# A change to a kernel

A Trainium2 kernel in raw Bass for eight cores. Each change is traced through the code before it is run; then its result is given, and at the end why.

## The inputs

The reference program's inputs, by name, type and shape, before any split over the cores:

~~~text
x: float32 [1, 1024, 128]
ctx_1024: float32 [1, 6404, 128]
g_xattn: float32 [2]
g_ffn: float32 [2]
L0_xattn_Wq: float32 [128, 128]
L0_xattn_Wk: float32 [128, 128]
L0_xattn_Wv: float32 [128, 128]
L0_xattn_gru_wih: float32 [384, 128]
L0_xattn_gru_whh: float32 [384, 128]
L0_xattn_gru_bih: float32 [384]
L0_xattn_gru_bhh: float32 [384]
L0_xattn_slot_norm_w: float32 [128]
L0_xattn_input_norm_w: float32 [128]
L0_ffn_centroids: float32 [64, 128]
L0_ffn_expert_biases: float32 [64]
L0_ffn_Ws_up: float32 [128, 64]
L0_ffn_Ws_down: float32 [64, 128]
L0_ffn_W_up: float32 [64, 128, 64]
L0_ffn_W_down: float32 [64, 64, 128]
L1_xattn_Wq: float32 [128, 1024]
L1_xattn_Wkv: float32 [128, 2048]
L1_xattn_Wo: float32 [1024, 128]
L1_xattn_ln_g: float32 [128]
L1_xattn_ln_b: float32 [128]
L1_ffn_w_router: float32 [128, 8]
L1_ffn_w_gating: float32 [128, 8]
L1_ffn_w_gate: float32 [8, 128, 512]
L1_ffn_w_up: float32 [8, 128, 512]
L1_ffn_w_down: float32 [8, 512, 128]
~~~

## The kernel

This version passes the check below. Parts that the changes do not touch are left out, as marked.

~~~python
import math
import concourse.bass as bass
from concourse import mybir
from contextlib import ExitStack
FP32 = mybir.dt.float32
BF16 = mybir.dt.bfloat16
FP16 = mybir.dt.float16
ALU = mybir.AluOpType
ACT = mybir.ActivationFunctionType
AX = mybir.AxisListType
NCORES = 8
P = 128
D = 128
T = 1024
TT = T // P
# ... lines 16 to 19 left out
UT = -(-M // P)
# ... lines 21 to 27 left out
LIFT = 12 * math.log(2.0)
VAL_SCALE = float(2 ** 20)
# ... lines 30 to 39 left out
def half(h):
    return slice(512 * h, 512 * h + 512)
# ... lines 42 to 46 left out
class Chain:
    def __init__(self, eng, sem, base=0):
        self.eng, self.sem, self.n = eng, sem, base
    def __call__(self, ins):
        self.n = self.n + 1
        ins.then_inc(self.sem, 1)
        self.eng.wait_ge(self.sem, self.n)
class Core:
# ... lines 55 to 58 left out
    def sem(self, name):
        return self.ctx.enter_context(self.nc.semaphore(name))
def build(nc, a, out):
    with ExitStack() as stack:
# ... lines 63 to 77 left out
        k.zbias_neg = k.sb("gru_z_bias_less", [P, 1])
# ... lines 79 to 87 left out
        k.norm_sems = [k.sem(f"own_norm_{n}") for n in ("root", "row", "turned", "ready", "dve")]
        k.ps = stack.enter_context(nc.psum_tensor("ps", [P, 8, 512], FP32))
        k.ld_x, k.ld_small, k.ld_slot_w, k.ld_w0, k.ld_join = (k.sem(f"ld_{n}") for n in ("x", "small", "slot_w", "w0", "join"))
        with ExitStack() as l0:
            k.slots = k.sb("slots_t", [P, T], FP32, l0)
# ... lines 93 to 96 left out
            k.pth = k.sb("ctx_rms_t_hi", [P, UT * P], FP16, l0)
            k.ptl = k.sb("ctx_rms_t_lo", [P, UT * P], FP16, l0)
            k.wqk = k.sb("slot_wqk", [P, D], FP32, l0)
            k.wvi = k.sb("slot_wvi", [P, 3 * D], FP32, l0)
            q = SlotQueries(k, l0)
            with ExitStack() as pro:
                prologue(k, pro, a, q)
            with ExitStack() as at:
                slot_attention(k, at, q)
        with ExitStack() as rest:
            k.w1 = k.sb("ffn1_w", [P, CH1, 3 * P], FP32, rest)
            k.ld_w1 = k.sem("ld_w1")
            with ExitStack() as f0:
                first_ffn(k, f0, a)
            with ExitStack() as a1:
                cross_attention(k, a1)
            with ExitStack() as f1:
                second_ffn(k, f1, out)
CHUNKS = [(0, 8), (8, 20), (20, 36), (36, UT)]
R = 4
class SlotQueries:
    def __init__(self, k, scope):
        self.k = k
        self.qh, self.ql = (k.sb(n, [P, T], FP16, scope) for n in ("slot_qh", "slot_ql"))
        self.e = k.sb("slot_exps", [P, R, T], FP32, scope)
# ... lines 122 to 138 stand in the diff
            act.activation(self.t[1][:, half(h)], self.k.ps[:, ss_banks[h], :], ACT.Ln, bias=self.k.eps6[:, :]).then_inc(self.log, 1)
            act.wait_ge(self.log, 2 * it + h - 1)
            act.activation(self.t[2][:, half(h)], self.t[1][:, half(h)], ACT.Exp, scale=-0.5).then_inc(self.root, 1)
    def scale(self, dve, it, h, q_bank):
        n = 2 * it + h - 1
        dve.wait_ge(self.root, n)
        dve.wait_ge(self.q_ps, n)
        dve.scalar_tensor_tensor(out=self.t[3][:, half(h)], in0=self.k.ps[:, q_bank, :], scalar=self.k.win_s[:, :],
                                 in1=self.t[2][:, half(h)], op0=ALU.mult, op1=ALU.mult).then_inc(self.scaled, 1)
    def highs(self, act, it):
        for h in range(2):
            act.wait_ge(self.scaled, 2 * it + h - 1)
            act.activation(self.qh[:, half(h)], self.t[3][:, half(h)], ACT.Copy).then_inc(self.high, 1)
    def lows(self, dve, it):
        for h in range(2):
            dve.wait_ge(self.high, 2 * it + h - 1)
            dve.tensor_tensor(self.ql[:, half(h)], self.t[3][:, half(h)], self.qh[:, half(h)], ALU.subtract).then_inc(self.low, 1)
def prologue(k, scope, a, q):
    nc, ps = k.nc, k.ps
    w = k.slot_w
    wq, wk, wv = (w[:, D * n:D * n + D] for n in range(3))
    wih = w[:, 3 * D:6 * D]
    wqv_t = k.sb("slot_wqv_t", [P, 2 * D], FP32, scope)
    x_st = k.sb("n0_stats", [P, TT, 6], FP32, scope)
    x_mv = k.sb("n0_mv", [P, TT, 2], FP32, scope)
# ... lines 164 to 170 left out
    root = k.sb("ctx_roots", [P, 2, UT], FP32, scope)
# ... lines 172 to 179 left out
    k.ld_ctx = [k.sem(f"ld_ctx{c}") for c in range(len(CHUNKS))]
    consts, ident_ready, x_stats, x_aggr, x_root, x_scaled, x_ready, x_turned, ms_ready, xr_scaled, xr_ready, xr_turned, xr_copied, q_ps, q_high, d_ch, p_ch = (
        k.sem(n) for n in ("consts", "ident", "x_stats", "x_aggr", "x_root", "x_scaled", "x_ready", "x_turned", "ms_ready", "xr_scaled", "xr_ready", "xr_turned", "xr_copied",
                         "pro_q_ps", "pro_q_high", "pro_dve", "pro_pool"))
    w_turned, wt_ready, w_ps, w_copied = (k.sem(f"sw_{n}") for n in ("turned", "wt", "ps", "copied"))
    stats_done, aggr_done, mask_ready, msq_ready, roots_done, scaled, p_act, p_pool, p_turned, pth_done, ptl_done = (
        k.sem(f"c_{n}") for n in ("stats", "aggr", "mask", "msq", "roots", "scaled", "p_act", "p_pool", "turned", "pth", "ptl"))
    win_ready = k.sem("win_ready")
    vo_ps, vo_done, qk_ps, qk_done, sum_ps, sum_done, bias_ready = (
        k.sem(f"join_{n}") for n in ("vo_ps", "vo", "qk_ps", "qk", "sum_ps", "sum", "bias"))
    groups = [[(g, min(g + GT, hi)) for g in range(lo, hi, GT)] for lo, hi in CHUNKS]
    flat = [g for chunk in groups for g in chunk]
    first = [sum(len(g) for g in groups[:c]) for c in range(len(CHUNKS) + 1)]
# ... lines 193 to 203 left out
    with nc.Block() as block:
# ... lines 205 to 220 left out
        def _(pool):
# ... lines 222 to 229 left out
            for c, (lo, hi) in enumerate(CHUNKS):
                pool.wait_ge(scaled, c + 1)
# ... lines 232 to 234 left out
                if c == 0:
                    pool.wait_ge(xr_scaled, 1)
                    for i in range(TT):
                        pool.tensor_scalar(xr[:, i, :], k.x[:, i, :], x_rs[:, 1, i:i + 1], x_rs[:, 2, i:i + 1],
                                           ALU.mult, ALU.add).then_inc(xr_ready, 1)
        @block.vector
        def _(dve):
# ... lines 242 to 264 left out
            def stats(c):
# ... lines 266 to 274 left out
                dve.tensor_scalar(msq[:, 1, lo:hi], mv[:, lo:hi, 1], 1e-5, None, ALU.add)
                dve.scalar_tensor_tensor(out=msq[:, 0, lo:hi], in0=msq[:, 0, lo:hi], scalar=1e-6, in1=mv[:, lo:hi, 1],
                                         op0=ALU.add, op1=ALU.add).then_inc(msq_ready, 1)
                dve.memset(k.rows[:, lo:hi, D], VAL_SCALE)
            def scales(c):
                lo, hi = CHUNKS[c]
                dve.wait_ge(roots_done, c + 1)
                chain(dve.reciprocal(recips[:, :, lo:hi], root[:, :, lo:hi]))
# ... lines 283 to 285 left out
                dve.tensor_scalar(rms_v[:, lo:hi], recips[:, 0, lo:hi], VAL_SCALE, None, ALU.mult).then_inc(scaled, 1)
                dve.scalar_tensor_tensor(out=k.lnr[:, lo:hi], in0=recips[:, 1, lo:hi], scalar=1.0 / VAL_SCALE,
                                         in1=root[:, 0, lo:hi], op0=ALU.mult, op1=ALU.mult)
                chain(dve.tensor_tensor(k.lnm[:, lo:hi], mv[:, lo:hi, 0], recips[:, 1, lo:hi], ALU.mult))
                ins = dve.tensor_scalar(k.lnm[:, lo:hi], k.lnm[:, lo:hi], -1.0, 1.0, ALU.mult, ALU.add)
# ... lines 291 to 294 left out
            def lows(c):
                for n in range(first[c], first[c + 1]):
                    lo, hi = flat[n]
                    at = slice(lo * P, hi * P)
                    dve.wait_ge(pth_done, n + 1)
                    dve.scalar_tensor_tensor(out=k.ptl[:, at], in0=ps[:, n % NB, 0:(hi - lo) * P], scalar=1.0 / VAL_SCALE,
                                             in1=k.pth[:, at], op0=ALU.mult, op1=ALU.subtract).then_inc(ptl_done, 1)
# ... lines 302 to 308 left out
            dve.tensor_tensor(k.bsum[:, :], k.cols[:, C_BIR:C_BIZ + 1], k.cols[:, C_BHR:C_BHZ + 1], ALU.add)
# ... lines 310 to 312 left out
            dve.tensor_scalar(k.zbias_neg[:, :], k.bsum[:, 1:2], -1.0, None, ALU.mult)
# ... lines 314 to 320 left out
            for h in range(2):
                dve.wait_ge(q_high, h + 1)
                dve.scalar_tensor_tensor(out=q.ql[:, half(h)], in0=ps[:, Q_BANK + h, :], scalar=k.win_s[:, :],
                                         in1=q.qh[:, half(h)], op0=ALU.mult, op1=ALU.subtract).then_inc(q.low, 1)
# ... lines 325 to 327 left out
        def _(pe):
            def turn(c):
                for n in range(first[c], first[c + 1]):
                    lo, hi = flat[n]
                    by_pool = sum(on_pool(j) for j in range(hi))
# ... lines 333 to 340 left out
            def join(which, lhs, rhs, r, done):
                for s in range(INNER // P // 2):
                    c = r * (INNER // P // 2) + s
                    for odd, at, b in joined(which, r):
                        ins = pe.matmul(ps[:, b, tile(s)], lhs[at, c, :], rhs[at, c, :], start=True, stop=True)
# ... lines 346 to 367 left out
            pe.wait_ge(q.slots_ready, 2)
            for h in range(2):
                pe.wait_ge(xr_copied, h + 1)
                pe.matmul(ps[:, Q_BANK + h, :], k.wqk[:, :], q.t[0][:, half(h)], start=True, stop=True).then_inc(q_ps, 1)
# ... lines 372 to 376 left out
            pe.wait_ge(q.low, 2)
# ... lines 378 to 389 left out
        def _(act):
# ... lines 391 to 393 left out
            act.activation(x_rt[:, 0, :], x_mv[:, :, 1], ACT.Sqrt, bias=k.eps5[:, :]).then_inc(x_root, 1)
            act.wait_ge(x_scaled, 1)
            for i in range(TT):
                act.activation(xn[:, i, :], k.x[:, i, :], ACT.Identity, bias=x_sc[:, 1, i:i + 1],
                               scale=x_sc[:, 0, i:i + 1]).then_inc(x_ready, 1)
            act.wait_ge(ms_ready, 1)
            act.activation(x_rt[:, 1, :], x_ms[:, :], ACT.Sqrt, bias=k.eps6[:, :]).then_inc(x_root, 1)
            def roots(c):
                lo, hi = CHUNKS[c]
                act.wait_ge(msq_ready, c + 1)
                act.activation(root[:, :, lo:hi], msq[:, :, lo:hi], ACT.Sqrt).then_inc(roots_done, 1)
            def rows(c):
                lo, hi = CHUNKS[c]
                act.wait_ge(scaled, c + 1)
                for j in range(lo, hi):
                    if not on_pool(j):
                        act.activation(k.rows[:, j, 0:D], k.rows[:, j, 0:D], ACT.Copy, scale=rms_v[:, j:j + 1]).then_inc(p_act, 1)
            def highs(c):
                for n in range(first[c], first[c + 1]):
                    lo, hi = flat[n]
                    act.wait_ge(p_turned, n + 1)
                    act.activation(k.pth[:, lo * P:hi * P], ps[:, n % NB, 0:(hi - lo) * P], ACT.Copy,
                                   scale=1.0 / VAL_SCALE).then_inc(pth_done, 1)
            def copy_joined(which, m, r, done, copied, **scale):
                act.wait_ge(done, r + 1)
                for odd, _, b in joined(which, r):
                    act.activation(heads_of(m, r, odd), ps[:, b, :].rearrange("p (s d) -> p s d", d=D), ACT.Copy,
                                   **scale).then_inc(copied, 1)
# ... lines 422 to 426 left out
            for h in range(2):
                act.wait_ge(x_turned, h + 1)
                act.activation(k.slots[:, half(h)], ps[:, X_BANK + h, :], ACT.Copy).then_inc(q.slots_ready, 1)
# ... lines 430 to 433 left out
            act.activation(k.wqk[:, :], ps[:, W_BANK, 0:D], ACT.Copy, scale=k.cols[:, C_WSLOT:C_WSLOT + 1]).then_inc(w_copied, 1)
# ... lines 435 to 437 left out
            act.activation(k.wvi[:, :], ps[:, W_BANK, 0:3 * D], ACT.Copy, scale=k.cols[:, C_WIN:C_WIN + 1]).then_inc(w_copied, 1)
            highs(0)
            for h in range(2):
                act.wait_ge(xr_turned, h + 1)
                act.activation(q.t[0][:, half(h)], ps[:, XR_BANK + h, :], ACT.Copy).then_inc(xr_copied, 1)
# ... lines 443 to 446 left out
            for h in range(2):
                act.wait_ge(q_ps, h + 1)
                act.activation(q.qh[:, half(h)], ps[:, Q_BANK + h, :], ACT.Copy, scale=k.win_s[:, :]).then_inc(q_high, 1)
            copy_joined("vo", k.wvo, 0, vo_ps, vo_done, scale=k.cols[:, C_LNG:C_LNG + 1])
            roots(3)
            highs(2)
            rows(3)
            act.preload_act_table(ACT.Exp)
            copy_joined("vo", k.wvo, 1, vo_ps, vo_done, scale=k.cols[:, C_LNG:C_LNG + 1])
            copy_joined("qk", k.wqk_h, 0, qk_ps, qk_done)
            highs(3)
            copy_sum(0, wvo_sum)
            copy_joined("qk", k.wqk_h, 1, qk_ps, qk_done)
            copy_sum(1, k.o_const)
def slot_attention(k, scope, sq):
    nc, ps, slots = k.nc, k.ps, k.slots
    wvi = k.wvi
    whh = [k.slot_w[:, D * (6 + n):D * (7 + n)] for n in range(3)]
    qh, ql, e, el, t, slots_ready = sq.qh, sq.ql, sq.e, sq.el, sq.t, sq.slots_ready
    LEAD = 3
    LAST_CUT = 608
    def cut(j):
        return 0 if j < UT - 2 else LAST_CUT
    mx, nb, sums, rec = (k.sb(f"slot_{n}", [P, R, 1], FP32, scope) for n in ("mx", "nb", "sums", "rec"))
    vh, vl = (k.sb(n, [P, R, D + 1], FP16, scope) for n in ("slot_vh", "slot_vl"))
    v32 = k.sb("slot_v32", [P, D + 1], FP32, scope)
    den = k.sb("slot_den", [P, 2, TT], FP32, scope)
# ... lines 474 to 480 stand in the diff
    u_dve, u_act, ut_ps, ut_sb, r_ps, z_ps, n_ps, r_ready, z_ready, zh_ready, rh_ready, n_ready, g_dve, own_turned = (
        k.sem(f"sg_{n}") for n in ("u_dve", "u_act", "ut_ps", "ut_sb", "r_ps", "z_ps", "n_ps", "r", "z", "zh", "rh", "n", "dve", "own_turned"))
    ACC = 4
    acc = [ps[:, ACC + i // 3, (D + 1) * (i % 3):(D + 1) * (i % 3) + D + 1] for i in range(TT)]
    AWAKE_OWN = 6
    AWAKE, AWAKE_GATES, AWAKE_LAST = 9, 10, 5
    OWN_CUT = UT - 3
    GR, GZ, GN, GH = 0, 2, 4, 6
    GATES_BESIDE = {UT - 2: (GZ, 1), UT - 1: (GR, 0)}
    LAST = NITER - 1
    LN_COUNT = (23, 23, UT - 46)
    LN_TILES = [{(8 if it == LAST else 2) * n: sum(LN_COUNT[:it]) + n for n in range(LN_COUNT[it])} for it in range(NITER)]
    def own_only(it):
        return it == LAST
    def tiles(it):
        return range(1 if own_only(it) else TT)
    def halves(it):
        return [slice(0, TO)] if own_only(it) else [half(0), half(1)]
    def gates_before(it):
        return 2 * it
    def dens_before(it):
        return 3 * it
    def u_on_act(i):
        return i // 3 == 1
    LAST_OF_BANK = (2, 5, 7)
    def u_before(it, on_act):
        return it * sum(u_on_act(i) == on_act for i in range(TT))
# ... lines 508 to 511 left out
    def ln_tile(it, j):
        return LN_TILES[it].get(j)
    def ln_bank(it):
        return 5 if own_only(it) else 7
    with nc.Block() as block:
        @block.tensor
        def _(pe):
            for it in range(NITER):
                n0, own = it * UT, own_only(it)
                if it:
                    sq.products(pe, it, 0, 2)
                    for h in range(2):
                        sq.mean_squares(pe, it, h, h)
                    sq.products(pe, it, 1, 3)
                def scores(j):
# ... lines 527 to 529 left out
                    if j == 0 and it:
                        for h in range(2):
                            pe.wait_ge(sq.high, 2 * it + h - 1)
                            o = ps[:, pair(it, j) + h, :]
                            pe.matmul(o, k.pth[:, tile(j)], qh[:, half(h)], start=True, stop=False)
                            pe.matmul(o, k.ptl[:, tile(j)], qh[:, half(h)], start=False, stop=False)
                        for h in range(2):
                            pe.wait_ge(sq.low, 2 * it + h + 1)
                            ins = pe.matmul(ps[:, pair(it, j) + h, :], k.pth[:, tile(j)], ql[:, half(h)], start=False, stop=True)
                        ins.then_inc(s_ready, 1)
                        return
                    for h in range(2):
                        if j == 0:
                            pe.wait_ge(sq.low, h + 1)
                        o = ps[:, pair(it, j) + h, :]
                        pe.matmul(o, k.pth[:, tile(j)], qh[:, half(h)], start=True, stop=False)
                        pe.matmul(o, k.pth[:, tile(j)], ql[:, half(h)], start=False, stop=False)
                        ins = pe.matmul(o, k.ptl[:, tile(j)], qh[:, half(h)], start=False, stop=True)
                    ins.then_inc(s_ready, 1)
                def last_values():
# ... lines 550 to 553 left out
                    for i in range(TT):
                        pe.matmul(acc[i], top(e[:, q, tile(i)]), vh[:, q, :], start=False, stop=False, skip_group_check=True)
                        pe.matmul(acc[i], top(e[:, q, tile(i)]), vl[:, q, :], start=False, stop=False, skip_group_check=True)
                        ins = pe.matmul(acc[i], el[:, q, tile(i)], vh[:, q, :], start=False, stop=False, skip_group_check=True)
                        if i in LAST_OF_BANK:
                            ins.then_inc(acc_done, 1)
                    pe.sem_inc(pv_done, 1)
                def values(j):
                    q = j % R
                    for i in tiles(it):
                        if i == 0:
                            pe.wait_ge(vh_ready, n0 + j + 1)
                        pe.matmul(acc[i], top(e[:, q, tile(i)]), vh[:, q, :], start=False, stop=False, skip_group_check=True)
                    for i in tiles(it):
                        if i == 0:
                            late = max(0, j - OWN_CUT + 1) if own else 0
# ... lines 570 to 572 left out
                        pe.matmul(acc[i], top(e[:, q, tile(i)]), vl[:, q, :], start=False, stop=False, skip_group_check=True)
                    for i in tiles(it):
                        if i == 0 and own:
# ... lines 576 to 578 left out
                        ins = pe.matmul(acc[i], el[:, q, tile(i)], vh[:, q, :], start=False, stop=False, skip_group_check=True)
                    ins.then_inc(pv_done, 1)
                def turn_ln(n):
# ... lines 582 to 584 left out
                    if n >= 1:
                        pe.wait_ge(nt_done, n)
                    pe.matmul(ps[:, ln_bank(it), 0:P], k.n_rows[:, n, 0, :], k.ident_h[:, :], start=True, stop=True)
                    pe.matmul(ps[:, ln_bank(it), P:2 * P], k.n_rows[:, n, 1, :], k.ident_h[:, :], start=True, stop=True).then_inc(nt_ps, 1)
                for n in [i % (1 if own else 3) for i in range(AWAKE if it else 3)]:
                    pe.matmul(ps[:, ACC + n, :], k.zero_h[:, 0:P], k.zero_h[:, :], start=True, stop=False, skip_group_check=True)
                width = halves(it)[0].stop
                def gate(bank, n, h, of_slots, first, stop):
                    lhs, rhs = (whh[n], slots) if of_slots else (wvi[:, n * D:n * D + D], t[4])
                    return pe.matmul(ps[:, bank + h, 0:width], lhs, rhs[:, halves(it)[h]], start=first, stop=stop)
                def early_gates(j):
                    if j in GATES_BESIDE:
                        bank, n = GATES_BESIDE[j]
                        pe.wait_ge(exp_done, n0 + j + 1)
                        for h in range(len(halves(it))):
                            gate(bank, n, h, True, True, False)
                for j in range(LEAD):
                    scores(j)
                if own:
                    for j in range(UT + 1):
                        if j + LEAD < UT:
                            scores(j + LEAD)
                        if j >= 1:
                            early_gates(j - 1)
                            values(j - 1)
                        turn_ln(ln_tile(it, j - 3))
                        if j >= UT - AWAKE_LAST:
                            pe.wait_ge(nt_done, UT)
                            keep_awake(k, pe, ln_bank(it), 1 if j + LEAD < UT else 3 if j < UT else AWAKE_LAST)
                else:
                    for j in range(UT):
                        early_gates(j)
                        if j == UT - 1:
                            last_values()
                        else:
                            values(j)
# ... lines 621 to 626 stand in the diff
                    pe.wait_ge(u_dve, u_before(it, False) + copied - by_act)
                    if by_act:
                        pe.wait_ge(u_act, u_before(it, True) + by_act)
                    ins = pe.transpose(ps[:, GN + i // 4, tile(i % 4)], t[3][:, tile(i)], k.ident[:, :])
                    if i % 4 == 3 or own:
# ... lines 632 to 640 stand in the diff
                    if h == 0 and not own:
                        gate(GH, 2, 0, True, True, True).then_inc(gh_ps, 1)
                    gate(GZ, 1, h, False, False, True).then_inc(z_ps, 1)
                    gate(GN, 2, h, False, True, True).then_inc(n_ps, 1)
                pe.wait_ge(z_ready, gates_before(it) + 1)
                keep_awake(k, pe, GZ, AWAKE_OWN if own else AWAKE_GATES)
            pe.wait_ge(slots_ready, 2 * NITER + 1)
            pe.transpose(ps[:, 0, 0:P], slots[:, 0:TO], k.ident[:, :]).then_inc(own_turned, 1)
        @block.scalar
        def _(act):
            for it in range(NITER):
# ... lines 652 to 659 stand in the diff
                    if n is None:
                        return
                    act.wait_ge(nt_ps, n + 1)
                    act.activation(k.n_t[:, n, :, :], ps[:, ln_bank(it), 0:2 * P].rearrange("p (a n) -> p a n", a=2),
                                   ACT.Copy).then_inc(nt_done, 1)
                def ln_high(n):
                    if n is not None:
                        act.activation(k.n_rows[:, n, 0, :], k.rows[:, n, 0:D], ACT.Identity, bias=k.lnm[:, n:n + 1],
                                       scale=k.lnr[:, n:n + 1]).then_inc(nh_ready, 1)
                def exps(j):
                    b = pair(it, j)
                    act.wait_ge(nb_ready, n0 + j + 1)
                    if j >= R:
                        act.wait_ge(pv_done, n0 + j - R + 1)
                    act.activation(e[:, j % R, :].rearrange("p (h n) -> p h n", h=2), ps[:, b:b + 2, :],
                                   ACT.Exp, bias=nb[:, j % R, :], accum_out=sums[:, j % R, :]).then_inc(exp_done, 1)
                def rows_high(j):
                    act.wait_ge(rec_ready, n0 + j + 1)
                    act.activation(vh[:, j % R, :], k.rows[:, j, :], ACT.Copy, scale=rec[:, j % R, :]).then_inc(vh_ready, 1)
                if own:
                    for j in range(UT + 1):
                        if j < UT:
                            exps(j)
                        if j >= 1:
                            rows_high(j - 1)
                        turned_ln(ln_tile(it, j - 6))
                        ln_high(ln_tile(it, j))
                else:
                    for j in range(UT):
                        exps(j)
                        rows_high(j)
                        ln_high(ln_tile(it, j))
                act.preload_act_table(ACT.Sigmoid)
                if it == 0:
                    act.activation(k.tg[:, :], k.gates[:, :], ACT.Tanh)
                r, z, hn_r, n_t, u_t, z_not = t
                g0, width = gates_before(it), halves(it)[0].stop
                last = len(halves(it)) - 1
                def new(h, at):
                    act.wait_ge(rh_ready, g0 + h + 1)
                    act.activation(ps[:, GR + h, 0:width], hn_r[:, at], ACT.Tanh, bias=k.cols[:, C_BIN:C_BIN + 1]).then_inc(n_ready, 1)
                if not own:
                    for i in tiles(it):
                        if u_on_act(i):
                            act.wait_ge(den_ready, dens_before(it) + i // 3 + 1)
                            act.activation(n_t[:, tile(i)], acc[i][:, 0:D], ACT.Copy, scale=den[:, 1, i:i + 1]).then_inc(u_act, 1)
                for h, at in enumerate(halves(it)):
                    act.wait_ge(ut_ps, g0 + h + 1)
                    act.activation(u_t[:, at], ps[:, GN + h, 0:width], ACT.Copy).then_inc(ut_sb, 1)
                for h, at in enumerate(halves(it)):
                    act.wait_ge(r_ps, g0 + h + 1)
                    act.activation(r[:, at], ps[:, GR + h, 0:width], ACT.Sigmoid, bias=k.bsum[:, 0:1]).then_inc(r_ready, 1)
                    if h:
# ... lines 713 to 718 stand in the diff
        def _(pool):
            for it in range(NITER):
                n0, own = it * UT, own_only(it)
                def ln_low(n):
                    if n is None:
                        return
                    if n >= 1:
                        pool.wait_ge(nl_ready, n)
                    pool.tensor_scalar(n32[:, :], k.rows[:, n, 0:D], k.lnr[:, n:n + 1], k.lnm[:, n:n + 1],
                                       ALU.mult, ALU.add).then_inc(n32_ready, 1)
                    pool.wait_ge(n32_ready, n + 1)
                    pool.wait_ge(nh_ready, n + 1)
                    pool.tensor_tensor(k.n_rows[:, n, 1, :], n32[:, :], k.n_rows[:, n, 0, :], ALU.subtract).then_inc(nl_ready, 1)
                for j in range(UT):
                    q = j % R
                    if own:
                        if j >= R:
                            pool.wait_ge(pv_done, n0 + j - R + 1)
                        if j % 2 == 0:
                            pool.wait_ge(exp_done, n0 + j + 1)
                            pool.tensor_tensor(el[:, q, 0:TO], e[:, q, 0:TO], top(e[:, q, 0:TO]), ALU.subtract).then_inc(el_pool, 1)
                        if j >= OWN_CUT:
                            continue
                        if j:
                            pool.wait_ge(vl_ready, n0 + j)
                        pool.wait_ge(rec_ready, n0 + j + 1)
                        pool.tensor_scalar(v32[:, :], k.rows[:, j, :], rec[:, q, :], None, ALU.mult).then_inc(v32_ready, 1)
                        pool.wait_ge(v32_ready, j + 1)
                        pool.wait_ge(vh_ready, n0 + j + 1)
                        pool.tensor_tensor(vl[:, q, :], v32[:, :], vh[:, q, :], ALU.subtract).then_inc(vl_ready, 1)
                        ln_low(ln_tile(it, j))
                        continue
                    pool.wait_ge(exp_done, n0 + j + 1)
                    if j >= R:
                        pool.wait_ge(pv_done, n0 + j - R + 1)
                    at = slice(cut(j), T)
                    pool.tensor_tensor(el[:, q, at], e[:, q, at], top(e[:, q, at]), ALU.subtract).then_inc(el_ready, 1)
# ... lines 756 to 763 stand in the diff
            for it in range(NITER):
                n0, own = it * UT, own_only(it)
                if it:
                    for h in range(2):
                        sq.scale(dve, it, h, 2 + h)
                    sq.lows(dve, it)
                def shift(j):
                    q, b = j % R, pair(it, j)
                    dve.wait_ge(s_ready, n0 + j + 1)
                    m_chain(dve.tensor_reduce(mx[:, q, :], ps[:, b:b + 2, :], AX.XY, ALU.max))
                    if j >= R:
                        dve.wait_ge(exp_done, n0 + j - R + 1)
                    dve.tensor_scalar(nb[:, q, :], mx[:, q, :], -1.0, LIFT, ALU.mult, ALU.add).then_inc(nb_ready, 1)
                def scaled(j):
                    q = j % R
                    dve.wait_ge(exp_done, n0 + j + 1)
                    if j >= R:
                        dve.wait_ge(pv_done, n0 + j - R + 1)
                    dve.reciprocal(rec[:, q, :], sums[:, q, :]).then_inc(rec_ready, 1)
                    if own:
                        if j % 2:
                            dve.tensor_tensor(el[:, q, 0:TO], e[:, q, 0:TO], top(e[:, q, 0:TO]), ALU.subtract).then_inc(el_dve, 1)
                        return
# ... lines 787 to 792 stand in the diff
                                             in1=vh[:, q, :], op0=ALU.mult, op1=ALU.subtract).then_inc(vl_ready, 1)
                def turned_ln(n):
                    if n is None:
                        return
                    dve.wait_ge(nt_ps, n + 1)
                    dve.tensor_scalar(k.n_t[:, n, :, :], ps[:, ln_bank(it), 0:2 * P].rearrange("p (a n) -> p a n", a=2),
                                      1.0, None, ALU.mult).then_inc(nt_done, 1)
                def own_rows_low(j):
                    q = j % R
                    dve.wait_ge(rec_ready, n0 + j + 1)
                    dve.wait_ge(vh_ready, n0 + j + 1)
                    dve.scalar_tensor_tensor(out=vl[:, q, :], in0=k.rows[:, j, :], scalar=rec[:, q, :],
                                             in1=vh[:, q, :], op0=ALU.mult, op1=ALU.subtract).then_inc(vl_last, 1)
                ahead = 2 if own else 1
                for j in range(ahead):
                    shift(j)
                for j in range(UT):
                    if own:
                        scaled(j)
                    if j + ahead < UT:
# ... lines 813 to 819 stand in the diff
                    own_rows_low(UT - 1)
                r, z, hn_r, zh, u_t, z_not = t
                n_t = zh
                g0, width = gates_before(it), halves(it)[0].stop
                def denominators(n):
                    if own:
                        dve.wait_ge(pv_done, n0 + UT)
                    else:
                        dve.wait_ge(acc_done, 3 * it + n + 1)
                    m = min(3, len(tiles(it)) - 3 * n)
                    of = slice(3 * n, 3 * n + m)
                    sums_n = ps[:, ACC + n, 0:m * (D + 1)].rearrange("p (i d) -> p i d", d=D + 1)[:, :, D]
                    g_chain(dve.tensor_scalar(den[:, 0, of], sums_n, SLOT_EPS * VAL_SCALE, None, ALU.add))
                    dve.reciprocal(den[:, 1, of], den[:, 0, of]).then_inc(den_ready, 1)
                def averages(n):
                    dve.wait_ge(den_ready, dens_before(it) + n + 1)
                    for i in range(3 * n, min(3 * n + 3, len(tiles(it)))):
                        dve.tensor_scalar(n_t[:, tile(i)], acc[i][:, 0:D], den[:, 1, i:i + 1], None, ALU.mult).then_inc(u_dve, 1)
                denominators(0)
                if not own:
                    denominators(1)
                averages(0)
                if not own:
                    denominators(2)
# ... lines 844 to 850 stand in the diff
                    dve.wait_ge(nz_ready, g0 + h + 1)
                    dve.wait_ge(zh_ready, g0 + h + 1)
                    at = halves(it)[h]
                    dve.tensor_tensor(slots[:, at], ps[:, GR + h, 0:width], zh[:, at], ALU.add).then_inc(slots_ready, 1)
                for h, at in enumerate(halves(it)):
                    dve.wait_ge(r_ready, g0 + h + 1)
                    if not own:
                        dve.wait_ge(gh_ps, it + 1)
                    g_chain(dve.scalar_tensor_tensor(out=hn_r[:, at], in0=ps[:, GH + h, 0:width],
                                                     scalar=k.cols[:, C_BHN:C_BHN + 1], in1=r[:, at],
                                                     op0=ALU.add, op1=ALU.mult))
                    if h:
                        less_z(h - 1)
                    dve.wait_ge(n_ps, g0 + h + 1)
                    dve.tensor_tensor(hn_r[:, at], ps[:, GN + h, 0:width], hn_r[:, at], ALU.add).then_inc(rh_ready, 1)
                    if h:
                        new_slots(h - 1)
                less_z(len(halves(it)) - 1)
                new_slots(len(halves(it)) - 1)
            dve.wait_ge(own_turned, 1)
            dve.scalar_tensor_tensor(out=k.x[:, 0, :], in0=ps[:, 0, 0:P], scalar=k.tg[:, 0:1], in1=k.x[:, 0, :],
                                     op0=ALU.mult, op1=ALU.add)
class OwnNorm:
    CHAINED = 4
    def __init__(self, k, scope, use):
# ... lines 876 to 880 left out
        self.root = k.sb(f"n{use}_root", [P, 1], FP32, scope)
        self.root_ready, self.row_ready, self.turned, self.ready, self.d_ch = k.norm_sems
    def vector(self, dve):
# ... lines 884 to 887 left out
        chain(dve.reciprocal(sc[:, 0:1], self.root[:, :]))
        chain(dve.scalar_tensor_tensor(out=sc[:, 1:2], in0=mv[:, 0:1], scalar=-1.0, in1=sc[:, 0:1], op0=ALU.mult, op1=ALU.mult))
        dve.tensor_scalar(self.xn[:, :], k.x[:, 0, :], sc[:, 0:1], sc[:, 1:2], ALU.mult, ALU.add).then_inc(self.row_ready, 1)
# ... lines 891 to 895 left out
    def scalar(self, act, bank, after=ACT.Exp):
        act.wait_ge(self.d_ch, self.CHAINED * (self.use - 1) + 2)
        act.activation(self.root[:, :], self.mv[:, 1:2], ACT.Sqrt, bias=self.k.eps5[:, :]).then_inc(self.root_ready, 1)
# ... lines 899 to 901 left out
class FirstExperts:
    UP, TURN, Y = 0, 4, 6
    AHEAD = 4
    def __init__(self, k, scope):
# ... lines 906 to 909 left out
        self.up_ready, self.in_ready, self.h_ready, self.turned, self.ht_ready, self.down_done, self.cw_ready = (
            k.sem(f"f0_{n}") for n in ("up", "in", "h", "turned", "ht", "down", "cw"))
# ... lines 912 to 944 left out
        ps, n = self.k.ps, len(self.groups)
# ... lines 946 to 970 left out
def first_ffn(k, scope, a):
    nc, ps = k.nc, k.ps
# ... lines 973 to 977 left out
    aff_ready, e_ready, zero, d_ch = (k.sem(f"top_{n}") for n in ("aff", "exp", "zero", "dve"))
    NORM_BANK, AFF_BANK = 6, 7
    aff = ps[:, AFF_BANK, 0:E0]
    with nc.Block() as block:
# ... lines 982 to 995 left out
        def _(act):
            norm.scalar(act, NORM_BANK, ACT.Silu)
            act.wait_ge(d_ch, 1)
            act.activation(sig[:, :], aff, ACT.Tanh, scale=0.5).then_inc(e_ready, 1)
# ... lines 1000 to 1002 left out
        def _(dve):
# ... lines 1004 to 1006 left out
            chain(dve.tensor_tensor(biased[:, :], aff, k.bias_e[:, :], ALU.add))
# ... lines 1008 to 1011 left out
            chain(dve.scalar_tensor_tensor(out=x.cw[:, 0:E0], in0=sig[:, :], scalar=1.0, in1=rest[:, :], op0=ALU.add, op1=ALU.mult))
            chain(dve.tensor_reduce(total[:, 0:1], x.cw[:, 0:E0], AX.X, ALU.add))
            dve.wait_ge(zero, 1)
            chain(dve.tensor_scalar(x.cw[:, E0:E0 + 1], total[:, 0:1], 2e-8, None, ALU.add))
# ... lines 1016 to 1018 left out
            dve.scalar_tensor_tensor(out=k.x[:, 0, :], in0=ps[:, x.Y, 0:D], scalar=total[:, 1:2], in1=k.x[:, 0, :],
                                     op0=ALU.mult, op1=ALU.add)
class SecondExperts:
    GATE, UP, Y = 0, 2, 4
    def __init__(self, k, scope):
# ... lines 1024 to 1026 left out
        self.up_ready, self.in_ready, self.h_ready, self.down_done, self.summed, self.cw_ready = (
            k.sem(f"f1_{n}") for n in ("up", "in", "h", "down", "summed", "cw"))
# ... lines 1029 to 1058 left out
    def vector(self, dve):
# ... lines 1060 to 1066 left out
        def summed(e):
# ... lines 1068 to 1072 left out
            return dve.scalar_tensor_tensor(out=k.x[:, 0, :], in0=k.ps[:, self.Y + e % 2, 0:D], scalar=self.cw[:, e:e + 1],
                                            in1=k.x[:, 0, :], op0=ALU.mult, op1=ALU.add).then_inc(self.summed, 1)
# ... lines 1075 to 1079 left out
def second_ffn(k, scope, out):
    nc, ps = k.nc, k.ps
# ... lines 1082 to 1088 left out
    lg_ready, x_ready, e_ready, d_ch, out_done = (k.sem(f"soft_{n}") for n in ("lg", "x", "exp", "dve", "out"))
    NORM_BANK, LOGIT_BANK = 6, 7
    lg = ps[:, LOGIT_BANK, 0:2 * E1].rearrange("p (g e) -> p g e", g=2)
    with nc.Block() as block:
# ... lines 1093 to 1100 left out
        def _(act):
# ... lines 1102 to 1104 left out
            act.activation(prob[:, 1, :], logit[:, 1, :], ACT.Exp, scale=10.0).then_inc(e_ready, 1)
# ... lines 1106 to 1108 left out
        def _(dve):
# ... lines 1110 to 1116 left out
            chain(dve.tensor_reduce(total[:, 0, :], prob[:, :, :], AX.X, ALU.add))
# ... lines 1118 to 1121 left out
            chain(dve.tensor_reduce(cs[:, 0:1], prod[:, :], AX.X, ALU.add))
            chain(dve.tensor_scalar(cs[:, 0:1], cs[:, 0:1], 1e-9, None, ALU.add))
# ... lines 1124 to 1132 left out
def cross_attention(k, scope):
    nc, ps = k.nc, k.ps
# ... lines 1135 to 1148 left out
    qk_ps, q0_done, q0h_done = (k.sem(f"xq_{n}") for n in ("qk_ps", "q0", "q0h"))
    NG = len(HEAD_GROUPS)
    NSB = 3
    ACC, SIDE, NSIDE = NSB, NSB + 2, 3
# ... lines 1153 to 1158 left out
    def width(n):
        return len(HEAD_GROUPS[n]) * TO
    def cols_of(n):
        return slice(HEAD_GROUPS[n][0] * TO, HEAD_GROUPS[n][0] * TO + width(n))
    def sums_of(n):
        return [("sum", n, s) for s in range(-(-len(HEAD_GROUPS[n]) // SUM_HEADS))]
# ... lines 1165 to 1183 left out
    def lows_till(u):
        return sum(is_dve(v) == is_dve(u) for v in range(u + 1))
    s_ready, exp_done, pool_low, dve_low, pv_done = (k.sem(f"x_{n}") for n in ("s", "exp", "pool_low", "dve_low", "pv"))
    side_ready, side_free, kz_ready, qh_ready, ql_ready, o_copied, o_done, y_ch, d_ch = (
        k.sem(f"x_{n}") for n in ("side_ready", "side_free", "kz", "qh", "ql", "o_copied", "o_done", "y", "dve"))
    NORM_BANK, Q_BANK = 7, 0
    with nc.Block() as block:
        @block.tensor
        def _(pe):
# ... lines 1193 to 1200 left out
            def side(use):
# ... lines 1202 to 1205 left out
                if kind == "max":
# ... lines 1207 to 1211 left out
                    if g == G - 1:
                        at = (hi - lo) * P
                        ins = pe.matmul(o[:, at:at + TAIL], q, k.n_t[:, FULL, 0, P - TAIL:P], start=True, stop=True)
# ... lines 1215 to 1224 left out
            def scores(u):
# ... lines 1226 to 1230 left out
                o, b, w = ps[:, u % NSB, 0:width(n)], n % 2, slice(0, width(n))
# ... lines 1232 to 1234 left out
            def values(u):
                n, j = divmod(u, UT)
                q, w = u % R, width(n)
# ... lines 1238 to 1270 left out
        def _(act):
            norm.scalar(act, NORM_BANK)
            for n in range(NG):
                act.wait_ge(qk_ps, n + 1)
                for dst, done in ((q0h, q0h_done), (q0, q0_done)):
                    act.activation(dst[:, cols_of(n)], ps[:, Q_BANK + n, 0:width(n)], ACT.Copy, scale=k.qk_scale[:, :]).then_inc(done, 1)
            def high(n):
                act.wait_ge(side_free, USE["shift", n, 0] + 1)
                act.activation(qh[:, n % 2, 0:width(n)], q2[:, 0:width(n)], ACT.Copy).then_inc(qh_ready, 1)
            def copy_sum(n):
# ... lines 1281 to 1283 left out
                act.activation(o_sum[:, 0:width(n)], ps[:, ACC + n % 2, 0:width(n)], ACT.Copy).then_inc(o_copied, 1)
            high(0)
            for u in range(STEPS):
                n, j = divmod(u, UT)
                w = width(n)
# ... lines 1289 to 1294 left out
                if j == HIGH_STEP and n + 1 < NG:
                    high(n + 1)
# ... lines 1297 to 1299 left out
        def _(pool):
            for u in range(STEPS):
                if not is_dve(u):
                    q, w = u % R, width(u // UT)
# ... lines 1304 to 1308 left out
        def _(dve):
            chain, y_chain = Chain(dve, d_ch), Chain(dve, y_ch)
            norm.vector(dve)
            def low_exps(u):
                if u < STEPS and is_dve(u):
                    q, w = u % R, width(u // UT)
# ... lines 1315 to 1318 left out
            def side(use):
                kind, n, m = use
                w = width(n)
# ... lines 1322 to 1329 left out
                else:
# ... lines 1331 to 1333 left out
                    for i, h in enumerate(hs):
                        y_chain(dve.scalar_tensor_tensor(out=k.o_const[:, :], in0=o[:, i, 0:D], scalar=o_rec[:, h:h + 1],
                                                         in1=k.o_const[:, :], op0=ALU.mult, op1=ALU.add))
                    dve.sem_inc(side_free, 1)
            def spread(n):
# ... lines 1339 to 1341 left out
                dve.tensor_scalar(kz[:, hs, :], cmax[:, hs].unsqueeze(2).to_broadcast([P, len(HEAD_GROUPS[n]), D]),
                                  -LIFT, 1.0 / D, ALU.add, ALU.mult).then_inc(kz_ready, 1)
            def low(n):
                dve.wait_ge(qh_ready, n + 1)
                w = width(n)
# ... lines 1347 to 1351 left out
            low(0)
            for u in range(STEPS):
# ... lines 1354 to 1357 left out
                if n + 1 < NG:
                    if j == SPREAD_STEP:
                        spread(n + 1)
                    if j == LOW_STEP:
                        low(n + 1)
            for use in last_uses:
                side(use)
            dve.scalar_tensor_tensor(out=k.x[:, 0, :], in0=k.o_const[:, :], scalar=k.tg[:, 2:3], in1=k.x[:, 0, :],
                                     op0=ALU.mult, op1=ALU.add)
# ... lines 1367 to 1411 left out
~~~

## The check

Each version is built for the chip and then run in the instruction-level simulator with its race detector on. The run must end, and the outputs must be finite and agree with the reference within bounds. A version can fail by a data race, a semaphore race, a deadlock, NaN or inf, wrong values, a read of memory that it has not written, or a refusal by the build. The simulator fills memory that was never written with NaN and refuses most reads of bytes that still belong to an earlier tile.

## Change 1, to the kernel above

~~~diff
--- before.py
+++ after.py
@@ -122,17 +122,21 @@
         self.el = k.sb("slot_exps_lo", [P, R, T], FP16, scope)
         self.t = [self.e[:, n, :] for n in range(R)] + [
             self.el[:, n:n + 2, :].rearrange("p a n -> p (a n)").bitcast(FP32) for n in range(0, R, 2)]
-        self.slots_ready, self.sq, self.q_ps, self.ss, self.log, self.root, self.scaled, self.high, self.low = (
-            k.sem(f"sq_{n}") for n in ("slots", "sq", "q_ps", "ss", "log", "root", "scaled", "high", "low"))
+        self.slots_ready, self.sq_pool, self.sq_act, self.q_ps, self.ss, self.log, self.root, self.scaled, self.high, self.low = (
+            k.sem(f"sq_{n}") for n in ("slots", "sq_pool", "sq_act", "q_ps", "ss", "log", "root", "scaled", "high", "low"))
     def products(self, pe, it, h, q_bank):
         pe.wait_ge(self.slots_ready, 2 * it + h + 1)
         pe.matmul(self.k.ps[:, q_bank, :], self.k.wqk[:, :], self.k.slots[:, half(h)], start=True, stop=True).then_inc(self.q_ps, 1)
     def mean_squares(self, pe, it, h, ss_bank):
-        pe.wait_ge(self.sq, 2 * it + h - 1)
+        pe.wait_ge(self.sq_act if h else self.sq_pool, it)
         pe.matmul(self.k.ps[:, ss_bank, :], self.k.mean_w[:, :], self.t[0][:, half(h)], start=True, stop=True).then_inc(self.ss, 1)
-    def square(self, act, it, h):
-        act.wait_ge(self.slots_ready, 2 * it + h + 1)
-        act.activation(self.t[0][:, half(h)], self.k.slots[:, half(h)], ACT.Square).then_inc(self.sq, 1)
+    def square_first(self, pool, it):
+        s = self.k.slots[:, half(0)]
+        pool.wait_ge(self.slots_ready, 2 * it + 1)
+        pool.tensor_tensor(self.t[0][:, half(0)], s, s, ALU.mult).then_inc(self.sq_pool, 1)
+    def square_last(self, act, it):
+        act.wait_ge(self.slots_ready, 2 * it + 2)
+        act.activation(self.t[0][:, half(1)], self.k.slots[:, half(1)], ACT.Square).then_inc(self.sq_act, 1)
     def roots(self, act, it, ss_banks):
         for h in range(2):
             act.wait_ge(self.ss, 2 * it + h - 1)
@@ -474,7 +478,7 @@
     n32 = k.sb("ctx_ln_f32", [P, D], FP32, scope)
     s_ready, nb_ready, exp_done, el_ready, rec_ready, vh_ready, vl_ready, vl_last, pv_done, m_dve, v32_ready = (
         k.sem(f"sm_{n}") for n in ("s", "nb", "exp", "el", "rec", "vh", "vl", "vl_last", "pv", "dve", "v32"))
-    den_ready, zn_ready, nz_ready, acc_done, gh_ps = (k.sem(f"sg_{n}") for n in ("den", "zn", "nz", "acc", "gh_ps"))
+    den_ready, zn_pool, zn_act, nz_ready, acc_done, gh_ps = (k.sem(f"sg_{n}") for n in ("den", "zn_pool", "zn_act", "nz", "acc", "gh_ps"))
     el_dve, el_pool = k.sem("sm_el_dve"), k.sem("sm_el_pool")
     n32_ready, nh_ready, nl_ready, nt_ps, nt_done = (
         k.sem(f"cn_{n}") for n in ("n32", "nh", "nl", "nt_ps", "nt_done"))
@@ -621,6 +625,9 @@
                         if j + LEAD < UT:
                             scores(j + LEAD)
                         turn_ln(ln_tile(it, j - 2))
+                if not own:
+                    pe.wait_ge(nt_done, sum(LN_COUNT[:it + 1]))
+                    gate(GH, 2, 1, True, True, True)
                 for i in tiles(it):
                     copied = 1 if own else max(i + 1, 3 if i < 4 else 6)
                     by_act = 0 if own else sum(u_on_act(m) for m in range(copied))
@@ -632,9 +639,6 @@
                         ins.then_inc(ut_ps, 1)
                 if own:
                     gate(GH, 2, 0, True, True, True)
-                else:
-                    pe.wait_ge(nt_done, sum(LN_COUNT[:it + 1]))
-                    gate(GH, 2, 1, True, True, True)
                 for h in range(len(halves(it))):
                     pe.wait_ge(ut_sb, gates_before(it) + h + 1)
                     gate(GR, 0, h, False, False, True).then_inc(r_ps, 1)
@@ -652,8 +656,7 @@
                 n0, own = it * UT, own_only(it)
                 if it:
                     act.preload_act_table_set("natural_log_exp_and_others")
-                    for h in range(2):
-                        sq.square(act, it, h)
+                    sq.square_last(act, it)
                     sq.roots(act, it, (0, 1))
                     sq.highs(act, it)
                 def turned_ln(n):
@@ -713,6 +716,8 @@
                         new(h - 1, halves(it)[h - 1])
                     act.wait_ge(z_ps, g0 + h + 1)
                     act.activation(z[:, at], ps[:, GZ + h, 0:width], ACT.Sigmoid, bias=k.bsum[:, 1:2]).then_inc(z_ready, 1)
+                    if h:
+                        act.activation(z_not[:, at], ps[:, GZ + h, 0:width], ACT.Sigmoid, bias=k.zbias_neg[:, :], scale=-1.0).then_inc(zn_act, 1)
                 new(last, halves(it)[last])
             act.preload_act_table(ACT.Sqrt)
         @block.gpsimd
@@ -756,8 +761,11 @@
                     ln_low(ln_tile(it, j))
                 for h, at in enumerate(halves(it)):
                     pool.wait_ge(z_ready, gates_before(it) + h + 1)
-                    pool.tensor_scalar(t[5][:, at], t[1][:, at], -1.0, 1.0, ALU.mult, ALU.add).then_inc(zn_ready, 1)
+                    if h == 0:
+                        pool.tensor_scalar(t[5][:, at], t[1][:, at], -1.0, 1.0, ALU.mult, ALU.add).then_inc(zn_pool, 1)
                     pool.tensor_tensor(t[3][:, at], t[1][:, at], slots[:, at], ALU.mult).then_inc(zh_ready, 1)
+                if not own:
+                    sq.square_first(pool, it + 1)
         @block.vector
         def _(dve):
             m_chain, g_chain = Chain(dve, m_dve), Chain(dve, g_dve)
@@ -787,6 +795,7 @@
                     if cut(j):
                         at = slice(0, cut(j))
                         dve.tensor_tensor(el[:, q, at], e[:, q, at], top(e[:, q, at]), ALU.subtract)
+                    turned_ln(ln_tile(it, j - 2))
                     dve.wait_ge(rec_ready, n0 + j + 1)
                     dve.wait_ge(vh_ready, n0 + j + 1)
                     dve.scalar_tensor_tensor(out=vl[:, q, :], in0=k.rows[:, j, :], scalar=rec[:, q, :],
@@ -813,7 +822,6 @@
                         shift(j + ahead)
                     if not own:
                         scaled(j)
-                        turned_ln(ln_tile(it, j - 4))
                     elif j > OWN_CUT:
                         own_rows_low(j - 1)
                 if own:
@@ -844,7 +852,7 @@
                     averages(2)
                 def less_z(h):
                     dve.wait_ge(n_ready, g0 + h + 1)
-                    dve.wait_ge(zn_ready, g0 + h + 1)
+                    dve.wait_ge(zn_act if h else zn_pool, it + 1)
                     n = ps[:, GR + h, 0:width]
                     dve.tensor_tensor(n, n, z_not[:, halves(it)[h]], ALU.mult).then_inc(nz_ready, 1)
                 def new_slots(h):
~~~

### Trace

1. The diff, in order.
- SlotQueries semaphores: `sq` splits into `sq_pool` and `sq_act`.
- `mean_squares`: waits for count `it` on one of the two.
- `square_first` (GpSimd) writes `t[0]` half 0, and `square_last` (ScalarE) writes `t[0]` half 1.
- Attention semaphores: `zn_ready` splits into `zn_pool` and `zn_act`.
- PE: `gate(GH, 2, 1, ...)`, bank 7, and its `nt_done` wait move ahead of the transposes. The old place loses both.
- ScalarE: `square_last` replaces the loop. A sigmoid with scale -1 writes `z_not` half 1 from bank 3.
- GpSimd: `z_not` only for half 0, and `square_first(pool, it + 1)` at the iteration's end.
- VectorE: `turned_ln` moves from after `scaled(j)` with `j - 4` to inside `scaled(j)`, before the `vl` write, with `j - 2`.
- `less_z` waits on the split semaphores with `it + 1`.

2. Squares. `slots_ready` is 2 after the prologue and gains 2 in each non-own iteration. `square_first(pool, 1)` at the end of iteration 0 waits for 3, which `new_slots(0)` supplies. `square_last(act, 1)` waits for 4. `mean_squares` with it=1 waits for 1 on each semaphore, and with it=2 for 2. GpSimd increments at the ends of iterations 0 and 1, and ScalarE at the starts of 1 and 2. The counts match.

3. Does `square_first` overwrite `r` half 0, which is also `t[0]` half 0, too early? The reader is the VectorE `g_chain(...)` instruction with `in1=r[:, at]`. Its chain wait precedes `new_slots(0)`, whose increment GpSimd waits for. The bytes are free. PE banks 0 and 2 are also free then: `new_slots(0)` has finished with bank 0, and `products` writes bank 2 only after `slots_ready` 3, which lies behind `z_ready` through the pool's `zh`.

4. `z_not` half 1 on ScalarE. `sigmoid(-x - b)` equals `1 - sigmoid(x + b)`, and `k.zbias_neg` is the negated `bsum[:, 1:2]`. The destination is `t[5]` half 1, which is `el` slot 3. PE read it in `values` or `last_values`, ahead of the gate matmul that raises `z_ps`. Matmuls complete in program order according to the Trainium skill's "TensorE: Matmul & The Clock Gate", so `z_ps` covers those reads. The source bank 3 is rewritten next by `products(pe, it, 1, 3)`, after `new_slots(1)`, which follows `nz_ready`, which follows `zn_act`. Operands are an SBUF output, a PSUM input and a [P, 1] bias, legal for ScalarE.

5. Counts of the split `zn`. Iterations 0, 1 and 2 wait for 1, 2 and 3 on `zn_pool`, and GpSimd gives one each. `zn_act` is waited on for 1 and 2 only, as the own iteration has a single half. These agree.

6. The moved GH gate. It writes bank 7, which is `ln_bank` in non-own iterations. The wait `nt_done >= sum(LN_COUNT[:it + 1])`, 23 for it=0, covers VectorE's reads of the last turned tile. The accumulators lie in banks 4 to 6, so the gate does not clear them. The gate still precedes `gh_ps`, raised later by the h=0 gate, so VectorE's read of bank 7 is ordered. This move depends on VectorE reaching all 23 `turned_ln` calls.

7. `turned_ln` on VectorE. Does its wait rest on something that VectorE itself has yet to do? `LN_TILES[0]` maps 0 to 0, 2 to 1, 4 to 2 and so on up to 44.
- j=0 and j=1: `ln_tile(0, -2)` and `ln_tile(0, -1)` are None, so the call returns.
- j=2: `ln_tile(0, 0)` is 0. `turned_ln(0)` executes `dve.wait_ge(nt_ps, n + 1)`, that is `nt_ps >= 1`.
- Only after this, in queue order, come the waits on `rec_ready` and `vh_ready` and the instruction that writes `vl[:, 2, :]` and increments `vl_ready` to 3.

8. Who raises `nt_ps` to 1? Only PE, in `turn_ln(0)`. In the non-own loop the order for each j is `early_gates(j)`, `values(j)`, `scores(j + LEAD)`, `turn_ln(ln_tile(it, j - 2))`. For j=0 and j=1 the last call is None. `turn_ln(0)` comes at j=2, after `values(2)`. No earlier call exists in iteration 0.

9. Does `values(2)` need VectorE's `vl` of the same step? Its second loop runs `pe.matmul(acc[i], top(e[:, q, tile(i)]), vl[:, q, :], ...)` with q=2. The wait lines just before that matmul are left out, but the printed `late = max(0, j - OWN_CUT + 1) if own else 0` gives 0 for this iteration. The operand is first written in `scaled(2)`, and GpSimd's non-own branch writes only `el`. Without a wait for that write, PE's read of slot 2 would be unordered with it, a data race in the passing version. Hence PE has to wait for `vl_ready` at 3 in step 2.

10. Closing the loop: VectorE waits for `nt_ps` 1 ahead of its `vl` for j=2. PE waits for that `vl` ahead of `turn_ln(0)`. Each queue is in order, and PE's reordering covers only LDWEIGHTS pulled ahead, not a semaphore wait passed by matmuls. Could work already issued help? `shift(3)` was issued earlier and feeds ScalarE's `exps(3)`. ScalarE then proceeds to `rows_high(3)`, needing `rec_ready` 4, and stops. GpSimd stops for lack of `exp_done`. Neither increments `nt_ps` or `vl_ready`. The cycle stands on every schedule.

11. The former arrangement had slack: with `j - 4` after `scaled(j)`, VectorE at j=4 awaited `turn_ln(0)` from PE step 2, whose `vl` was already issued. The new call removes both the two-step lag and the position after `vl`.

12. Weighing. Squares, the split semaphores, the ScalarE `z_not` and the GH move all close, and each is reached only after the first attention loop. The cycle in step 2 of iteration 0 is certain and comes earlier than any of them. The forecast is a deadlock between VectorE's wait on `nt_ps` and PE's wait for `vl`.

Verdict before the run: it deadlocks (chance of passing: 3 in 100).

### Result

The version deadlocked.

~~~text
DeadlockException: Deadlock detected!
simulate(): machine quiescent with 42 timeline(s) still parked — deadlock:
  core 0 I-5279: parked on SemWait { wait: SyncWait { sync_type: semaphore, id: 168, ant_name: Some("sm_rec"), wait_mode: sem_ge_imm, wait_value: Some(4), wait_reg: None }, receive_overhead_ns: 8 }
  core 0 I-6185: parked on SemWait { wait: SyncWait { sync_type: semaphore, id: 166, ant_name: Some("sm_exp"), wait_mode: sem_ge_imm, wait_value: Some(5), wait_reg: None }, receive_overhead_ns: 8 }
  core 0 I-7153: parked on SemWait { wait: SyncWait { sync_type: semaphore, id: 186, ant_name: Some("cn_nt_ps"), wait_mode: sem_ge_imm, wait_value: Some(1), wait_reg: None }, receive_overhead_ns: 7 }
  core 0 I-843: parked on SemWait { wait: SyncWait { sync_type: semaphore, id: 170, ant_name: Some("sm_vl"), wait_mode: sem_ge_imm, wait_value: Some(3), wait_reg: None }, receive_overhead_ns: 29 }
[cut]
~~~

## Trying a fix

Steps 7 to 10 found this: `cn_nt_ps` 1 is VectorE's wait in `turned_ln(0)` and `sm_vl` 3 is PE's at j=2; `sm_rec` 4 and `sm_exp` 5 park ScalarE and GpSimd behind them. A lag of three keeps the new place and needs only PE's previous step.

~~~diff
--- before.py
+++ after.py
@@ -796,5 +796,5 @@
                         at = slice(0, cut(j))
                         dve.tensor_tensor(el[:, q, at], e[:, q, at], top(e[:, q, at]), ALU.subtract)
-                    turned_ln(ln_tile(it, j - 2))
+                    turned_ln(ln_tile(it, j - 3))
                     dve.wait_ge(rec_ready, n0 + j + 1)
                     dve.wait_ge(vh_ready, n0 + j + 1)
~~~

At j=3 VectorE waits for `turn_ln(0)` of PE step 2, whose `vl` and `shift(3)` are already issued. The last tile, key 44, is copied at j=47, which the former lag of four already shows to be inside the loop, so `nt_done` still reaches 23. The remaining risk is a race or a wrong count in the squares, `z_not` or the moved gate, none of which has run yet; their orders appear to close. Chance of passing: 85 in 100.

The patched version passed the check.

The run confirms that a lag of three removes the cycle and that the split semaphores, the squares, `z_not` and the moved gate pass beside it, though no run tested any of them alone; the version was not run on a chip. The patch cures the fault: the call keeps its new place before the `vl` write and gives up one step of the change's `j - 2`. The waits at the head of `scores` and `turn_ln` stand in left-out lines, so it is the run, not the printed code, that shows PE's step 2 to need nothing further from VectorE. The printed code shows no second place to mend.

## Why change 1 failed

An instruction behind a wait in its own queue does not issue, so a wait must not need work that another queue does only after an increment still behind that wait. The rule comes from the code and the message. Before the change, the lag of `j - 4` and the place after `scaled(j)` each kept VectorE's wait behind the `vl` that PE needed. A chip would hang likewise.

The trace in hindsight. The forecast of the deadlock was right, by the real cause; steps 7 to 10 decided it, and step 10 also predicted where ScalarE and GpSimd would stop.

Step 9 is false in "GpSimd's non-own branch writes only `el`". That branch also calls `ln_low(ln_tile(it, j))`, which writes `n32` and `k.n_rows`. It still writes no `vl`, so the conclusion stands.

Step 9 inferred PE's wait for `vl_ready` 3 from left-out lines, and the message bears it out.

The closures in steps 2 to 6 were not reached in the failing run. The patched version keeps those lines and passes, which supports them in the simulator.

To carry over. When a consumer's wait moves ahead of an increment on the same queue, or its lag behind the producer's loop shrinks, list what the producer must await before the increment that the wait counts, and check that none of it now lies behind the moved wait.
